# A change to a kernel

A Trainium2 kernel in raw Bass. Each change is traced through the code before it is run; then its result is given, and at the end why.

## The kernel

This version passes the check below. Parts that the changes do not touch are left out, as marked.

~~~python
import numpy as np
import concourse.bass as bass
from concourse import mybir
from contextlib import ExitStack
F32 = mybir.dt.float32
BF16 = mybir.dt.bfloat16
F16 = mybir.dt.float16
I32 = mybir.dt.int32
U8 = mybir.dt.uint8
ALU = mybir.AluOpType
ACT = mybir.ActivationFunctionType
AX = mybir.AxisListType
B, S, D = 4, 512, 128
KEYS = 77
H, HD = 16, 8
HD2 = 64
P = 128
TB = S // P
NT = B * TB
HK = H * KEYS
RG = 4
GK = H // RG * KEYS
CK = B * KEYS
NC = -(-HK // P)
LAST = HK - (NC - 1) * P
E = 8
# ... lines 27 to 30 left out
VE = HD + 1
HALF = 4
PIECES = 3
BANK = 512
NEG = -3.0e38
SEL = HID2 + J2 + J2 * D + 1
# ... lines 37 to 49 left out
X0, F0, X1, F1, X2, MLA, MOE, X3, F3 = range(9)
KV1 = 2
ROUNDS = {X0: 1, F0: 1, X1: 2, F1: 1, X2: 1, MLA: 2, MOE: 1, X3: 1, F3: 1}
# ... lines 53 to 55 left out
ROUND0 = {s: before(ROUNDS, s, KV1) + (KV1 if s == X1 else 0) for s in range(9)}
TURN0 = {s: before(TURNED, s, 1) + (1 if s == X1 else 0) + (B - 1 if s == X0 else 0) for s in range(9)}
X_NEW = {X0: NT, F0: NT, X1: NT, F1: 2 * B, X2: NT, MLA: B, MOE: NT * E, X3: NT, F3: B}
XNEW0 = {s: 2 + sum(X_NEW[i] for i in range(s)) for s in range(10)}
LAYER = {X0: 0, X1: 1, X2: 2, X3: 3}
KV_PS0 = {X0: 0, X1: 2, X2: 3, X3: 3 + H}
KV_SB0 = {X0: 0, X3: 3}
FOLD = {X0: 0, X3: 1}
# ... lines 64 to 69 stand in the diff
EARLY = 3
# ... lines 71 to 75 left out
UNITS, QUADS, WAYS = 2 * B, 4 * B, 4
# ... lines 77 to 80 left out
SIGNS = 96
# ... lines 82 to 87 stand in the diff
                                              ("turn", 4, -3, 0, QUADS), ("out", 8, 15, 0, UNITS),
# ... lines 89 to 105 left out
class Tile:
    def __init__(self, g, u, k):
        self.k = k
        self.n = k if g is None else g * u + k
        self.group = k // TB if g is None else (g + k // TB if u == TB else None)
    def slot(self, m):
        return self.k % m
# ... lines 113 to 128 left out
class Chain:
    def __init__(self, eng, sem, base=0):
        self.eng, self.sem, self.base, self.k = eng, sem, base, 0
    def link(self, ins):
        self.k += 1
# ... lines 134 to 140 stand in the diff
          ("1gw", E), ("1bo", D), ("below", P), ("lane", P), ("step", NT), ("tile", SLOTS),
# ... lines 142 to 157 left out
def build(nc, x_in, packed, w_ffn1, w_moe, w_mla, split2, w_ffn3, rope, mask1, mask3, normed1, sums1, out):
    ctx = ExitStack()
    with ctx:
        def sb(name, shape, dt=F32):
            return ctx.enter_context(nc.sbuf_tensor(name, shape, dt))
        def sem(name):
            return ctx.enter_context(nc.semaphore(name))
        W = sb("W", [P, PACKED])
        def w(name, rows=P):
            a, n = PLACE[name]
            return W[0:rows, a:a + n]
        x = sb("x", [P, NT, D])
        FT = sb("FT", [P, B * S])
# ... lines 171 to 174 left out
        KBD = sb("KBD", [P, B, HK])
        KBG = KBD[:, :, :].rearrange("p b n -> p (b n)")[:, 0:B * GK].rearrange("p (b n) -> p b n", b=B)
        VW = sb("VW", [P, B, NC, D])
        VBD = sb("VBD", [P, HK])
        att = sb("att", [P, 4, HK])
        PT = sb("PT", [P, 2, NC, P])
        C = sb("C", [P, B * HK])
        U = sb("U", [P, E * EXPERT])
        mask_u8 = sb("mask_u8", [P, NT * KEYS], U8)
        mask3_u8 = sb("mask3_u8", [P, CK], U8)
        identb = sb("identb", [P, P], BF16)
        cmaskb = sb("cmaskb", [P, HK], BF16)
        tg = sb("tg", [P, 8])
# ... lines 188 to 195 left out
        mx = sb("mx", [P, 2, H])
        rs = sb("rs", [P, 2, H])
        ri = sb("ri", [P, 2, H])
        rec = sb("rec", [P, TB, RG, 2])
# ... lines 200 to 211 left out
        VBD_at = (VBD[:, :], att[:, 3, :])
        VBD0_at = VBD_at + (C[:, HK:2 * HK], C[:, 2 * HK:3 * HK])
        KBD_flat = KBD[:, :, :].rearrange("p b n -> p (b n)")
        KBD_rows = KBD[:, :, :].rearrange("p b n -> p (b n)")
        kT_s = att[:, 0, 0:CK]
        vT_s = PT[:, 0, 0:4, :].rearrange("p c n -> p (c n)")[:, 0:CK]
# ... lines 218 to 226 left out
        sinT = U[:, 11264 + S:11264 + 2 * S]
# ... lines 228 to 235 stand in the diff
        PT_flat = PT[:, :, :, :].rearrange("p a c n -> p (a c n)")
        mask3_f = PT_flat[:, 0:CK]
# ... lines 238 to 260 left out
        W2M = U[:, E * HID2:2 * E * HID2].rearrange("p (e j d) -> p e j d", e=E, d=D)
# ... lines 262 to 268 stand in the diff
        unused = (C[:, 2 * B * S + S:2 * B * S + S + S // 2].bitcast(BF16), U[:, 8192 + S:8192 + S + S // 2].bitcast(BF16))
# ... lines 270 to 295 left out
        ps = ctx.enter_context(nc.psum_tensor("ps", [P, 8, BANK], F32))
# ... lines 297 to 302 left out
        s_stats, s_aggr, s_ve, s_rstd, s_xn = map(sem, ("stats_done", "aggregated", "var_eps", "rstd_done", "normed"))
        turned, turned_sb = sem("turned"), sem("turned_copied")
        x_new = sem("x_new")
        gate_chain, exp_gate = sem("gate_chain"), sem("exp_gate")
        router_ps = sem("router_ps")
        w_ready, wT_ps, wT_sb, wb_ps = sem("w_ready"), sem("wT_ps"), sem("wT_sb"), sem("wb_ps")
# ... lines 309 to 315 stand in the diff
        fold_ps, fold_act, fold_dve = sem("fold_ps"), sem("fold_act"), sem("fold_dve")
        ctx_sb = sem("ctx_projected")
        staged, scores, scores_read, rowmax, shifted = map(sem, ("q_staged", "scores", "scores_read", "rowmax", "shifted"))
        expd, rowsum, recip, probs, probsT_ps, probsT, attn_out = map(
            sem, ("exp_done", "rowsum", "recip", "probs", "probsT_ps", "probsT", "attn_out"))
# ... lines 321 to 336 stand in the diff
        lanes_set, entered, plan_ps = sem("lanes_set"), sem("entered"), sem("plan_ps")
# ... lines 338 to 341 left out
# ... lines 342 to 347 stand in the diff
                   (probsT, 3), (attn_out, 2)]
        def tiles_before(s):
            return LAYER[s] * NT
        def wait(eng, sm, value):
            if isinstance(value, int) and value <= 0:
                return
            eng.wait_ge(sm, value)
# ... lines 355 to 362 left out
        def batch(t, b):
            v = t[:, bass.ds(b, 1)]
            return v.rearrange("p b n -> p (b n)") if len(v.shape) == 3 else v.rearrange("p b c n -> p (b c n)")
        def heads(a):
            return a.rearrange("p (h k) -> p h k", k=KEYS)
        def by_group(a):
            return a.rearrange("p (g h k) -> p g h k", g=RG, k=KEYS)
        def group_scores(s):
            if s == X2:
                return heads(flat[:, 0:HK])
            return ps[:, 0:RG, 0:GK].rearrange("p g (h k) -> p g h k", k=KEYS)
        def over_group_keys(a):
            return a.rearrange("p (g h) -> p g h", g=RG).unsqueeze(3).to_broadcast([P, RG, H // RG, KEYS])
        SPLIT = H - 6
        def over_keys(a):
            return a.unsqueeze(2).to_broadcast([P, H, KEYS])
# ... lines 379 to 394 left out
        def read(name, n):
            return READS[name, n]
# ... lines 397 to 446 left out
            def stack(side, n):
                b, c = divmod(n, 4)
                sp.wait_ge((k_spilled, q_spilled)[side], 16 * (b + 1))
                for i in range(PIECES):
                    for j in range(PIECES):
                        at = HD * (PIECES * i + j)
                        src = split2[side, b, (i, j)[side], 32 * c:32 * c + 32, :].rearrange("(d g) n -> d g n", g=WAYS)
                        sp.dma_start((keys, queries)[side][at:at + HD, n % HOLD, :, :], src)\
                            .then_inc(stacked[n % HOLD], 16)
# ... lines 456 to 476 left out
        def _(pe):
# ... lines 478 to 524 left out
            def fold_values(s, wo, b):
                n = FOLD[s] * B + b
                pe.wait_ge(vbd, n + 1)
                pe.wait_ge(vw_sb, n + (3 if s == X0 else 1))
# ... lines 529 to 535 stand in the diff
            def keys_values(s, part=None):
                if s in (X0, X3):
# ... lines 538 to 540 left out
                    if part in (0, None):
# ... lines 542 to 550 stand in the diff
# ... lines 551 to 579 left out
            def cross(s):
                n0 = tiles_before(s)
                def score(t):
# ... lines 583 to 595 left out
                    else:
# ... lines 597 to 607 stand in the diff
                    if isinstance(t.n, int) and t.n == 0 and s in FOLD:
                        pe.wait_ge(vw_sb, (FOLD[s] + 1) * B + 1)
                    if s == X1 and t.n == 0:
                        pe.wait_ge(turned_sb, TURN0[X1] + 2 * B + 1)
                    for k in range(3):
# ... lines 613 to 619 left out
                        q.then_inc(probsT_ps, 1)
# ... lines 621 to 639 stand in the diff
# ... lines 640 to 643 left out
                    q.then_inc(attn_out, 1)
                if s != X2:
# ... lines 646 to 660 stand in the diff
                x0 = XNEW0[MOE]
# ... lines 662 to 675 left out
                for c in range(B):
                    pe.wait_ge(extra_read, read("rows", c))
                    up(c, 0)
                    for u in range(1, units):
# ... lines 680 to 685 left out
                        if c == 0 and u == 4:
# ... lines 687 to 692 stand in the diff
# ... lines 693 to 927 left out
            def score(step, way):
                n, g = divmod(step, WAYS)
                t, i = WAYS * step + way, TB - 1 - way
                if g == 0 and way == 0:
                    pe.wait_ge(stacked[n % HOLD], 16 * 2 * PIECES * PIECES * (n // HOLD + 1))
                wait(pe, qk_max, t - RINGS + 1)
                mm(ps[:, 2 * (t % RINGS), 0:(i + 1) * P], queries[0:STACK, n % HOLD, g, i * P:(i + 1) * P],
                   keys[0:STACK, n % HOLD, g, 0:(i + 1) * P], start=True, stop=True).then_inc(qk_ps, 1)
# ... lines 936 to 960 left out
            for k in STEPS:
# ... lines 962 to 972 left out
                if 0 <= k - LAG < TB * QUADS:
# ... lines 974 to 981 stand in the diff
# ... lines 982 to 994 left out
            def rotate(b):
                pe.wait_ge(q_sb, b + B + 1)
# ... lines 997 to 1020 stand in the diff
            pe.wait_ge(pol_sb, 1)
# ... lines 1022 to 1047 left out
        def _(act):
# ... lines 1049 to 1068 left out
            def fold_values(s, b):
                n = b + FOLD[s] * B
                act.wait_ge(vw_ps, n + (5 if s == X0 else 3))
                copy_vw(b, fold_bank(s, b)).then_inc(vw_sb, 1)
# ... lines 1073 to 1079 stand in the diff
                        act.wait_ge(kv_ps, KV_PS0[s] + 1)
# ... lines 1081 to 1087 stand in the diff
                            go(raw_rows[:, half * 4 * D:(half + 1) * 4 * D], ps[0:KEYS, 2 + half, :], ACT.Copy)
                        go(means_s, ps[:, 0, 0:D], ACT.Copy, scale=2.0 / D).then_inc(kv_sb, 1)
# ... lines 1090 to 1098 left out
            def cross(s, scale):
                n0 = tiles_before(s)
                k0 = 3 if s == X2 else 4
                def stage(t):
                    act.wait_ge(scores, t.n + n0 + 1)
                    q = FT[:, bass.ds(t.n * P, P)]
                    if s == X1:
                        go(qs[:, t.slot(2), :], q, ACT.Copy, scale=HD ** -0.5).then_inc(staged, 1)
                    else:
                        go(qs[:, t.slot(2), :], q, ACT.Copy).then_inc(staged, 1)
# ... lines 1109 to 1124 left out
                def evacuate(t):
                    act.wait_ge(attn_out, t.n + n0 + 1)
                    for k in range(3):
                        act.wait_ge(probsT_ps, t.n * 3 + 3 * n0 + k + 7)
                        if k < 2:
                            go(PT[:, t.slot(2), 4 * k:4 * k + 4, :].rearrange("p c n -> p (c n)"), ps[:, k0 + k, :],
                               ACT.Copy).then_inc(probsT, 1)
# ... lines 1132 to 1140 stand in the diff
                        act.wait_ge(turned_sb, TURN0[X1] + 2 * B + 1)
                if s == X0:
                    return stage, evacuate, exponent
                if s == X1:
                    def stage_next(t):
                        if not isinstance(t.n, int) or t.n >= 2:
# ... lines 1147 to 1161 stand in the diff
            def copy_wT(n):
                act.wait_ge(wT_ps, n + 1)
                go(wT_s, ps[:, 2, 0:P], ACT.Copy).then_inc(wT_sb, 1)
            def hidden():
                units = E * J2
                for c in range(B):
                    for u in range(units):
# ... lines 1169 to 1171 left out
                        if c == 0 and u == 4:
# ... lines 1173 to 1178 stand in the diff
            def routed():
# ... lines 1180 to 1194 left out
                def weigh(j):
                    act.wait_ge(out_ps, j + 1)
                    act.wait_ge(weight_set, j + 1)
                    if j >= SENT:
                        act.wait_ge(sent[j % SENT], 16 * (j // SENT))
                    go(result[:, j % SENT, :], ps[:, 6 + j % 2, 0:D], ACT.Copy, scale=weight[:, j % RING:j % RING + 1])\
                        .then_inc(out_sb, 1)
# ... lines 1202 to 1394 left out
            def exponent(step, j):
                n, g = divmod(step, WAYS)
                t = WAYS * step + j
                if g == 0 and j == 0:
                    wait(act, pv_ps, n - 1)
                act.wait_ge(kq_ps, t + 1)
                go(probabilities(n, g)[:, j * S:j * S + S - j * P], ps[:, 2 * (t % RINGS) + 1, 0:S - j * P], ACT.Exp)\
                    .then_inc(kq_exp, 1)
            for k in STEPS:
# ... lines 1404 to 1415 left out
                if now:
                    exponent(k, 2)
# ... lines 1418 to 1425 stand in the diff
# ... lines 1426 to 1428 left out
                go(xT_at[b % 2], ps[:, 7 if b % 2 == 0 else 3, :], ACT.Copy).then_inc(turned_sb, 1)
# ... lines 1430 to 1450 stand in the diff
                turned_copy(F3, b, 0, [(FT[:, cols(b)], None, None)])
            act.wait_ge(pol, 1)
# ... lines 1453 to 1467 left out
        def _(pool):
# ... lines 1469 to 1487 left out
            def cross(s):
                n0 = tiles_before(s)
                def normalize(t):
                    pool.wait_ge(recip, t.n + n0 + 1)
# ... lines 1492 to 1497 stand in the diff
            pool.wait_ge(kv_sb, KV_SB0[X0] + 2)
# ... lines 1499 to 1636 left out
            for k in STEPS:
# ... lines 1638 to 1649 left out
                if rest == 0 and 0 <= n < B - 1:
# ... lines 1651 to 1675 stand in the diff
            v = nc.vector
# ... lines 1677 to 1709 left out
            def rows_of(t, b):
                return lambda i: t[:, b * TB + i, :]
# ... lines 1712 to 1743 left out
            def cross(s):
# ... lines 1745 to 1794 left out
                def update(t):
                    dve.wait_ge(attn_out, t.n + n0 + 3)
# ... lines 1797 to 1812 stand in the diff
# ... lines 1813 to 1897 left out
            def experts():
# ... lines 1899 to 1901 left out
                for c in range(B):
                    for e in range(E):
# ... lines 1904 to 1914 left out
                        if c == 0 and e == 5:
# ... lines 1916 to 1921 stand in the diff
                        if c >= 1 and e == 4:
                            normed_x3(c - 1)
            def mix_and_moments(b):
                xb, yb = x[:, b * TB:(b + 1) * TB, :], y[:, b * TB:(b + 1) * TB, :]
                stt(xb, yb, tg[:, 6:7], xb, ALU.mult, ALU.add).then_inc(x_mixed, 1)
                dve.wait_ge(x_mixed, b + 1)
# ... lines 1928 to 1945 stand in the diff
# ... lines 1946 to 2056 left out
            v.tensor_copy(identb[:, :], w("ident")).then_inc(bf_done, 1)
# ... lines 2058 to 2080 left out
            def add_experts(t):
# ... lines 2082 to 2088 left out
                m.then_inc(e0_added, 1)
            def add_scaled(t):
# ... lines 2091 to 2097 stand in the diff
                else:
                    dve.wait_ge(x_new, XNEW0[F0] + TB)
# ... lines 2100 to 2174 left out
            def beside(name, n):
                if name == "out":
                    b, c = divmod(n, 2)
# ... lines 2178 to 2185 stand in the diff
                elif name == "write":
# ... lines 2187 to 2215 left out
            rows_for_experts(B - 1)
# ... lines 2217 to 2223 stand in the diff
                roping.link(tt(rope_b, ps[:, 7 if b == B - 1 else 4 + b % 2, :], sinT, ALU.mult))
                tt(FT[:, cols(b)], rope_a, rope_b, ALU.add).then_inc(roped, 1)
                dve.wait_ge(roped, b + 1)
            rope3(0)
# ... lines 2228 to 2234 stand in the diff
            moments_of_x(F3, EARLY)
            for b in range(B):
                normed(ROUND0[F3] + b, None, rows_of(x, b), rows_of(y, b), b)
            for b in range(B):
                yb = y[:, b * TB:(b + 1) * TB, :]
                dve.wait_ge(turned, TURN0[F3] + b + 2)
# ... lines 2241 to 2247 stand in the diff
            c.link(tt(G3[:, 0, :, :], lg, of(w("bp2")), ALU.add))
# ... lines 2249 to 2271 left out
def _rows(v, n=P):
    out = np.zeros((P, v.size), v.dtype)
    out[:n] = v
    return out
# ... lines 2276 to 2279 left out
def _pack(i):
    f = np.float32
    ident = np.eye(P, dtype=f)
    rot = np.zeros((P, P), f)
# ... lines 2284 to 2288 left out
    two = lambda a: a.reshape(8, P, D).transpose(1, 0, 2).reshape(P, 8 * D)
# ... lines 2290 to 2295 stand in the diff
        "ctxT": i["ctx_1024"].reshape(CK, D).T,
# ... lines 2297 to 2318 left out
        "mwo": i["L2_ffn_Wo"], "mg": np.stack([i["L2_ffn_g1"], i["L2_ffn_g2"]], 1), "mgw": i["L2_ffn_gate_w"],
# ... lines 2320 to 2326 stand in the diff
    order = [n for items in GROUPS.values() for n, _ in items]
    for n in order:
        assert v[n].shape == (P, PLACE[n][1]), (n, v[n].shape)
    return np.ascontiguousarray(np.concatenate([v[n] for n in order], 1))
# ... lines 2331 to 2333 left out
    at = np.array([HD * h + r // WAYS % HD for r, h in enumerate(head_of)])
# ... lines 2335 to 2385 left out
~~~

## The check

Each version is built for the chip and then run in the instruction-level simulator with its race detector on. The run must end, and the outputs must be finite and agree with the reference within bounds. A version can fail by a data race, a semaphore race, a deadlock, NaN or inf, wrong values, a read of memory that it has not written, or a refusal by the build. The simulator fills memory that was never written with NaN and refuses most reads of bytes that still belong to an earlier tile. The race detector takes semaphore waits and drains, with what follows from them, as order. Queue order serves between TensorE's matmuls and transposes, except in the row-tile case below; on another engine it does not order a compute instruction's write after an earlier compute instruction's read, whatever the distance. It also counts as data races, when nothing orders them, two engines on one PSUM bank and 32-partition quadrant, reads included; two matmuls from different row tiles of one tiling mode into one bank and quadrant; and two Pool instructions in which different Q7 cores both read or both write the same 16 partitions, the cores being counted from each operand's start partition. A wait on an engine's compute instruction covers its earlier compute instructions. Most reads of SBUF or PSUM bytes last written under another tensor's name are refused, padding included.

## Change 1, to the kernel above

~~~diff
--- before.py
+++ after.py
@@ -64,6 +64,7 @@
 KEYED = {X0: 0, X1: 1, X3: 2}
 SHARES = [(h, r, min(KEYS, r + P - (h * KEYS + r) % P)) for h in range(H)
           for r in (0, P - h * KEYS % P) if r < KEYS]
+E0_LINKS = NT * (HALF - 1)
 WARM = {MLA: 8, F3: 6}
 FOLDS = 3 * H
 BY_DVE = FOLDS // 3
@@ -82,6 +83,9 @@
 STACK = PIECES * PIECES * HD
 PROB = 3 * S + P
 VROW = H * 2 * VE
+PART = ((0, 116), (116, 115), (231, KEYS))
+HELD = ((0, 0), (0, 1), (1, 1), (1, 2), (2, 3))
+VWIDE = 2 * len(HELD) + 1
 VCOLS = TB * VROW + 2 * (16 - VE)
 def extra(k):
     for name, every, offset, first, count in (("keys", 16, -20, 1, B), ("queries", 16, -18, 1, B), ("values", 16, -6, 0, B),
@@ -134,7 +138,7 @@
         ins.then_inc(self.sem, 1)
         self.eng.wait_ge(self.sem, self.base + self.k)
 GROUPS = {
-    "a": [("ident", P), ("hm", H), ("hg", H // RG), ("desc", E), ("gates", 8), ("ctxT", CK),
+    "a": [("ident", P), ("hm", H), ("hg", H // RG), ("hk", len(HELD)), ("desc", E), ("gates", 8), ("ctxT", CK),
           ("0wq", D), ("0wk", D), ("0wv", D), ("0wo", D), ("0b", 3), ("0bo", D)],
     "k": [("1wq", D), ("1wkv", 2 * D), ("1gb", 4), ("1gv", 2 * D)],
     "b": [("0we", E * D), ("0eb", D), ("0rw", E), ("0rb", E),
@@ -228,8 +232,7 @@
         W1E = U[:, :].rearrange("p (e n) -> p e n", e=E)
         KBD_flat = KBD[:, :, :].rearrange("p b n -> p (b n)")
         VW_flat = VW[:, :, :, :].rearrange("p b c n -> p (b c n)")
-        k3_s, v3_s, kA_s, kB_s = (KBD_flat[:, 3 * HK + k * CK:3 * HK + (k + 1) * CK] for k in range(4))
-        VBD3_at = VBD_at + (KBD_flat[:, HK:2 * HK], KBD_flat[:, 2 * HK:3 * HK])
+        k3_s, kA_s, kB_s = (KBD_flat[:, 3 * HK + k * CK:3 * HK + (k + 1) * CK] for k in range(3))
         xn1 = KBD_flat[:, 0:NT * ROW].rearrange("p (t d) -> p t d", d=ROW)
         kv_rows = [KBD_flat[0:KEYS, 2100 + r * TB * D:2100 + (r + 1) * TB * D].rearrange("p (t d) -> p t d", d=D)
                    for r in range(KV1)]
@@ -262,7 +265,18 @@
         W3F = U[:, 4096:4096 + E * SEL].rearrange("p (e n) -> p e n", e=E)
         mneg = C[:, 0:NT * KEYS].rearrange("p (t k) -> p t k", k=KEYS)
         rope_a, rope_b = PT[:, 0, 4:8, :].rearrange("p c n -> p (c n)"), PT[:, 1, 0:4, :].rearrange("p c n -> p (c n)")
-        nb3 = C[:, 0:B * HK // 2].bitcast(BF16).rearrange("p (b n) -> p b n", b=B)
+        VH = VW_flat[:, 0:B * 3 * P].rearrange("p (b j g r) -> p b j g r", b=B, j=3, r=32)
+        OH = VW_flat[:, 1536:1536 + B * 3 * 32].rearrange("p (b j r) -> p b j r", b=B, j=3)
+        bias_h = VW_flat[:, 1920:2048]
+        taken_h = VW_flat[:, 2048:2048 + 2 * P].rearrange("p (a n) -> p a n", a=2)
+        weighed_h = VW_flat[:, 2304:2304 + 2 * P].rearrange("p (a n) -> p a n", a=2)
+        over_sum = VW_flat[:, 2560:2560 + P]
+        PH = PT_flat[:, 0:3 * RG * P].rearrange("p (c n) -> p c n", n=P)
+        ctx3 = att[:, 3, 0:B * 3 * KEYS].rearrange("p (b i k) -> p b i k", b=B, i=3)
+        seen3 = C[:, 2048:2048 + B * 3 * KEYS].rearrange("p (b i k) -> p b i k", b=B, i=3)
+        seen, hidden_keys = VBD[:, 0:CK], VBD[:, CK:2 * CK]
+        per_batch = VBD[:, 2 * CK:2 * CK + 8 * B].rearrange("p (k b) -> p k b", b=B)
+        even = VBD[:, 2 * CK + 8 * B:2 * CK + 8 * B + 32]
         c_s = C[:, 0:B * S]
         o_s = C[:, B * S:2 * B * S].rearrange("p (t d) -> p t d", d=D)
         oT_s = C[:, 2 * B * S:2 * B * S + S]
@@ -309,7 +323,7 @@
         wb_added, wb_sb = sem("wb_added"), sem("wb_sb")
         q_ps, q_sb = sem("q_ps"), sem("q_sb")
         side_ps, side_sb, offset_set = sem("side_ps"), sem("side_sb"), sem("offset_set")
-        rot_ps, rope_chain, roped = sem("rot_ps"), sem("rope_chain"), sem("roped")
+        rot_ps, roped = sem("rot_ps"), sem("roped")
         y_set, tables_set, scratch = sem("y_set"), sem("tables_set"), sem("scratch")
         kv_ps, kv_sb, kv_chain = sem("kv_ps"), sem("kv_sb"), sem("kv_chain")
         kbd, vbd, vw_ps, vw_sb, vw_bo = map(sem, ("kbd_done", "vbd_done", "vw_ps", "vw_sb", "vw_bo"))
@@ -321,16 +335,16 @@
         mla_ps, mla_sb, zeros_set, ones_set, mask_set = map(sem, ("mla_ps", "mla_sb", "zeros_set", "ones_set", "mask_set"))
         extra_ps, extra_read = sem("extra_ps"), sem("extra_read")
         qk_ps, qk_max, kq_ps, kq_exp = map(sem, ("qk_ps", "qk_max", "kq_ps", "kq_exp"))
-        diag_set, pv_ps, oT_sb, m_rec = map(sem, ("diag_set", "pv_ps", "oT_sb", "m_rec"))
+        diag_set, pv_ps, oT_sb = map(sem, ("diag_set", "pv_ps", "oT_sb"))
         first_ps, k_flat, q_flat, k_chain, q_chain, k_split, q_split = map(
             sem, ("first_ps", "k_flat", "q_flat", "k_chain", "q_chain", "k_split", "q_split"))
         k_spilled, q_spilled, rows_zero, nm_chain, nm_split, neg_set = map(
             sem, ("k_spilled", "q_spilled", "rows_zero", "nm_chain", "nm_split", "neg_set"))
         stacked = [sem(f"stacked{r}") for r in range(HOLD)]
-        e0_ps, e0_scaled, e0_added, e0_pair, e0_half, e0_chain = map(
-            sem, ("e0_ps", "e0_scaled", "e0_added", "e0_pair", "e0_half", "e0_chain"))
+        e0_ps, e0_scaled, e0_added, e0_pair, e0_half, dve_chain = map(
+            sem, ("e0_ps", "e0_scaled", "e0_added", "e0_pair", "e0_half", "dve_chain"))
         up_ps, silu, gated, down_ps = map(sem, ("up_ps", "silu", "gated", "down_ps"))
-        pol, pol_sb, sel_done, sel_chain = sem("pol"), sem("pol_sb"), sem("sel_done"), sem("sel_chain")
+        pol, pol_sb, sel_done = sem("pol"), sem("pol_sb"), sem("sel_done")
         h3_ps, h3_sb, r3_ps, r3_sb, o3_ps = map(sem, ("h3_ps", "h3_sb", "r3_ps", "r3_sb", "o3_ps"))
         stored, x_mixed = sem("stored"), sem("x_mixed")
         rank_chain, counted, rank_ps, rows_set = sem("rank_chain"), sem("counted"), sem("rank_ps"), sem("rows_set")
@@ -342,6 +356,7 @@
         gi_ps, silu1, gated1, out_ps, out_sb = sem("gi_ps"), sem("silu1"), sem("gated1"), sem("out_ps"), sem("out_sb")
         sent = [sem(f"sent{r}") for r in range(SENT)]
         sum_made = sem("sum_made")
+        cross_ps, cross_taken, x_biased = map(sem, ("cross_ps", "cross_taken", "x_biased"))
         rows_in = [sem(f"rows_in{b}") for b in range(B)]
         CREDITS = [(turned, B), (turned_sb, B), (q_ps, B - 1), (q_sb, B - 1), (vw_ps, 4), (vw_sb, 3), (up_ps, 2), (silu, 2), (down_ps, 4),
                    (x_new, 2), (scores, 2), (scores_read, 1), (shifted, 1), (expd, 2), (probs, 2), (probsT_ps, 6),
@@ -529,7 +544,7 @@
                 for c in range(NC):
                     m = P if c < NC - 1 else LAST
                     to = ps[0:m, fold_bank(s, b) + c // 4, (c % 4) * D:(c % 4 + 1) * D]
-                    t = mm(to, (VBD_at if s == X0 else VBD3_at)[b][:, c * P:c * P + m], wo, start=True, stop=c > 0)
+                    t = mm(to, VBD_at[b][:, c * P:c * P + m], wo, start=True, stop=c > 0)
                     if c == 0:
                         t = mm(to, ident, w(f"{LAYER[s]}bo"), start=False, stop=True)
                 t.then_inc(vw_ps, 1)
@@ -542,9 +557,10 @@
                         mm(ps[:, k0, 0:CK], w(f"{l}wk"), w("ctxT"), start=True, stop=True).then_inc(kv_ps, 1)
                     if part in (1, None):
                         mm(ps[:, k0 + 1, 0:CK], w(f"{l}wv"), w("ctxT"), start=True, stop=True).then_inc(kv_ps, 1)
-                    if part in (2, None):
+                    if part is None:
                         pe.wait_ge(kv_sb, KV_SB0[s] + 2)
                     if part == 2:
+                        pe.wait_ge(kv_sb, KV_SB0[s] + 1)
                         mm(ps[:, 2, 0:CK], w("rot"), k3_s, start=True, stop=True).then_inc(kv_ps, 1)
                 elif s == X1:
                     pe.wait_ge(ld["k"], 16)
@@ -597,11 +613,7 @@
                         for g in range(RG):
                             rows = slice(32 * g, 32 * g + 32)
                             m = mm(ps[:, g, 0:GK], qs[rows, t.slot(2), :], batch(KBG, t.group)[rows, :],
-                                   start=True, stop=s != X3)
-                        if s == X3:
-                            for g in range(RG):
-                                m = mm(ps[:, g, 0:GK], identb[:, :], batch(nb3, t.group)[:, g * GK:(g + 1) * GK],
-                                       start=False, stop=True)
+                                   start=True, stop=True)
                     m.then_inc(scores, 1)
                 def turn_probs(t):
                     pe.wait_ge(probs, t.n + n0 + 3)
@@ -621,19 +633,11 @@
                 def late_fold(t):
                     if s == X1 and t.n + 2 < B:
                         turn_q1(t.n + 2)
-                    if s == X3 and t.n == 0:
-                        rotate(B - 1)
-                        pe.wait_ge(roped, B - 1)
-                        pe.wait_ge(q_sb, 2 * B)
-                    if s == X3 and t.n + 2 < B:
-                        fold_values(s, w(f"{LAYER[s]}wo"), t.n + 2)
                 def product(t):
                     if s == X0 and t.n in (0, 2 * TB, 3 * TB):
                         pe.wait_ge(side_sb, side_piece(PARTS * (t.n // TB - 1) - 1) + 1 if t.n else side_query(3) + 1)
                     if s == X1 and t.n == 0:
                         pe.wait_ge(values_in, 16 * len(SHARES))
-                    if s == X3 and t.n == 0:
-                        pe.wait_ge(roped, B)
                     pe.wait_ge(x_new, t.n + XNEW0[s] - (1 if s == X2 else 0))
                     for k in range(3):
                         pe.wait_ge(probsT, t.n * 3 + 3 * n0 + k + 4)
@@ -646,15 +650,72 @@
                     pe.wait_ge(kbd, KEYED[s] + 1)
                 if s == X2:
                     pe.wait_ge(vw_bo, 1)
-                elif s == X3:
-                    pe.wait_ge(vw_sb, FOLD[s] * B + 3)
-                if s == X2:
                     pe.wait_ge(bf_done, 2)
-                if s == X3:
-                    pe.wait_ge(tables_set, 4)
                 if s == X0:
                     return score, product, turn_probs
                 skewed_loop(pe, [(score, 0), (late_fold, 0), (product, 3), (turn_probs, 2)], NT, TB if s == X2 else NT)
+            def head_values():
+                pe.wait_ge(extra_read, read("route", B - 1))
+                pe.wait_ge(tables_set, 6)
+                pe.wait_ge(kv_chain, 5)
+                for j, (a, m) in enumerate(PART):
+                    for b in range(B):
+                        t = mm(ps[0:m, (3, 6, 7)[j], b * P:(b + 1) * P], ctx3[:, b, :, :].rearrange("p i k -> p (i k)")[:, a % 231:a % 231 + m],
+                               w("3wv"), start=True, stop=True)
+                    t.then_inc(vw_ps, 1)
+                for b in range(B):
+                    for j, (a, m) in enumerate(PART):
+                        at = (3 * b + j) * 32
+                        mm(ps[0:m, 2, at:at + 32], seen3[:, b, :, :].rearrange("p i k -> p (i k)")[:, a % 231:a % 231 + m],
+                           even[:, :], start=True, stop=True)
+                to = ps[:, 2, 3 * P:4 * P]
+                mm(to, w("3b")[:, 2:3].to_broadcast([P, P]), w("3wo"), start=True, stop=False)
+                mm(to, ident, w("3bo"), start=False, stop=True).then_inc(vw_ps, 1)
+            def headwise(s, wo):
+                n0, m0 = tiles_before(s), 0
+                def score(t):
+                    pe.wait_ge(shifted, n0 + t + 1)
+                    if t % TB == 0:
+                        pe.wait_ge(roped, t // TB + 1)
+                    for g in range(RG):
+                        rows = slice(32 * g, 32 * g + 32)
+                        m = mm(ps[:, g, 0:GK], FT[rows, t * P:(t + 1) * P], KBG[rows, t // TB, :], start=True, stop=True)
+                    m.then_inc(scores, 1)
+                def output(t):
+                    pe.wait_ge(probs, n0 + t + 3)
+                    mm(ps[:, 7, 2 * P:3 * P], weighed_h[:, t % 2, :], wo, start=True, stop=True).then_inc(cross_ps, 1)
+                def turn_exp(t):
+                    pe.wait_ge(expd, n0 + t + 3)
+                    for j, (a, m) in enumerate(PART):
+                        pe.wait_ge(probsT, 3 * (n0 + t) + j + 1)
+                        for g in range(RG):
+                            q = pe.transpose(ps[0:m, 4 + j, g * P:(g + 1) * P],
+                                             att[:, 2 + t % 2, g * GK + a:g * GK + a + m], ident)
+                        q.then_inc(probsT_ps, 1)
+                def weigh(t):
+                    wait(pe, cross_taken, m0 + t)
+                    for j, (a, m) in enumerate(PART):
+                        pe.wait_ge(probsT, 3 * (n0 + t) + j + 4)
+                        for g in range(RG):
+                            mm(ps[32 * g:32 * g + 32, 7, 0:P], VH[0:m, t // TB, j, g, :], PH[0:m, RG * j + g, :],
+                               start=(j == 0), stop=(j == 2))
+                        for g in range(RG):
+                            q = mm(ps[32 * g:32 * g + 32, 7, P:2 * P], OH[0:m, t // TB, j, :], PH[0:m, RG * j + g, :],
+                                   start=False, stop=(j == 2))
+                    q.then_inc(attn_out, 1)
+                pe.wait_ge(kbd, KEYED[s] + 1)
+                for k in range(NT + 3):
+                    if k < NT:
+                        score(k)
+                    if k == 0:
+                        rotate(B - 1)
+                    if 0 <= k - 3 < NT:
+                        output(k - 3)
+                    if 0 <= k - 2 < NT:
+                        turn_exp(k - 2)
+                        if k == 2:
+                            pe.wait_ge(roped, B)
+                        weigh(k - 2)
             def experts():
                 units = E * J2
                 per = E * TB
@@ -687,6 +748,8 @@
                             beside("rows", B - 1)
                         if c == 0 and u == 6:
                             beside("route", B - 1)
+                        if c == 2 and u == 4:
+                            head_values()
                     down(c, units - 1)
             def project2(us):
                 pe.wait_ge(ld["c"], 16)
@@ -974,8 +1037,8 @@
                     weigh(*divmod(k - LAG, TB))
                 if extra(k) is not None:
                     beside(*extra(k))
-                if k in (16 * B + 7, 16 * B + 8):
-                    keys_values(X3, k - 16 * B - 7)
+                if k == 16 * B + 7:
+                    keys_values(X3, 0)
                 if ahead:
                     score(k + LEAD, 3)
                 if now:
@@ -997,24 +1060,21 @@
                 wait(pe, roped, b - 1)
                 mm(ps[:, 7 if b == B - 1 else 4 + b % 2, :], w("rot"), FT[:, b * S:(b + 1) * S], start=True, stop=True)\
                     .then_inc(rot_ps, 1)
-            pe.wait_ge(extra_read, read("route", B - 1))
+            pe.wait_ge(vw_sb, VWIDE + B + 3)
             turn_x3(0)
             turn_x3(1)
             q3(0)
-            pe.wait_ge(kv_chain, 5)
-            fold_values(X3, w("3wo"), 0)
             starts(pe, X3)
             rotate(0)
             q3(1)
             turn_x3(2)
             rotate(1)
-            fold_values(X3, w("3wo"), 1)
             q3(2)
             turn_x3(3)
             rotate(2)
             q3(3)
             pe.wait_ge(turned_sb, TURN0[X3] + B + 1)
-            cross(X3)
+            headwise(X3, w("3wo"))
             prepare(F3, None)
             pe.wait_ge(turned_sb, TURN0[F3] + B + 1)
             mm(ps[:, 6, 0:B], w("wp1"), FT[:, S - 1:B * S:S], start=True, stop=True).then_inc(pol, 1)
@@ -1073,7 +1133,7 @@
             def keys_values(s, part=None):
                 if s in (X0, X3):
                     b_ = w(f"{LAYER[s]}b")
-                    k_to, v_to = (kT_s, vT_s) if s == X0 else (k3_s, v3_s)
+                    k_to = kT_s if s == X0 else k3_s
                     k0 = 0 if s == X0 else 2
                     act.wait_ge(*((ld["a"], 16) if s == X0 else (ld["e"], 32)))
                     if part in (0, None):
@@ -1081,7 +1141,7 @@
                         go(k_to, ps[:, k0, 0:CK], ACT.Identity, bias=b_[:, 1:2]).then_inc(kv_sb, 1)
                     if part in (1, None):
                         act.wait_ge(kv_ps, KV_PS0[s] + 2)
-                        go(v_to, ps[:, k0 + 1, 0:CK], ACT.Identity, bias=b_[:, 2:3]).then_inc(kv_sb, 1)
+                        go(vT_s, ps[:, k0 + 1, 0:CK], ACT.Identity, bias=b_[:, 2:3]).then_inc(kv_sb, 1)
                     if s == X0:
                         act.wait_ge(kv_ps, KV_PS0[X1] + 1)
                         for half in range(2):
@@ -1132,9 +1192,6 @@
                         else:
                             go(PT[:, t.slot(2), 8, :], ps[:, k0 + 2, 0:P], ACT.Copy)
                             go(PT[0:LAST, t.slot(2), 9, :], ps[0:LAST, k0 + 2, P:2 * P], ACT.Copy).then_inc(probsT, 1)
-                def late_fold(t):
-                    if s == X3 and isinstance(t.n, int) and t.n + 2 < B:
-                        fold_values(s, t.n + 2)
                 def last_queries(t):
                     if isinstance(t.n, int) and t.n == 1:
                         queries1(B - 1)
@@ -1147,15 +1204,50 @@
                             stage(t)
                     steps = [(stage_next, -1), (evacuate, 3), (exponent, 1), (last_queries, 0)]
                     return stage, lambda: skewed_loop(act, steps, NT, TB)
-                def stage_last(t):
-                    if isinstance(t.n, int) and t.n == TB - 1:
+                skewed_loop(act, [(stage, 0), (evacuate, 3), (exponent, 1)], NT, TB)
+            def head_values(n):
+                act.wait_ge(vbd, B + 1)
+                if n == VWIDE - 1:
+                    act.wait_ge(vw_ps, B + 8)
+                    go(bias_h, ps[:, 2, 3 * P:4 * P], ACT.Copy, scale=tg[:, 3:4]).then_inc(vw_sb, 1)
+                    return
+                (j, i), pair = HELD[n % len(HELD)], n % len(HELD)
+                m, mine = PART[j][1], slice(i * HD, (i + 1) * HD)
+                if n < len(HELD):
+                    act.wait_ge(vw_ps, B + 5 + j)
+                    go(VH[0:m, :, j, :, mine], ps[0:m, (3, 6, 7)[j], :].rearrange("p (b g r) -> p b g r", b=B, g=RG)[:, :, :, mine],
+                       ACT.Copy, scale=w("hk", m)[:, pair:pair + 1]).then_inc(vw_sb, 1)
+                else:
+                    act.wait_ge(vw_ps, B + 8)
+                    go(OH[0:m, :, j, mine], ps[0:m, 2, 0:3 * P].rearrange("p (b j r) -> p b j r", b=B, j=3)[:, :, j, 0:HD],
+                       ACT.Copy, scale=w("hk", m)[:, pair:pair + 1]).then_inc(vw_sb, 1)
+            def headwise(s, scale):
+                n0, m0 = tiles_before(s), 0
+                def exponent(t):
+                    act.wait_ge(shifted, n0 + t + 2)
+                    act.wait_ge(probsT_ps, 3 * (n0 + t) + 3)
+                    go(att[:, 2 + t % 2, :], att[:, t % 2, :], ACT.Exp, scale=scale).then_inc(expd, 1)
+                def take(t):
+                    act.wait_ge(cross_ps, m0 + t + 1)
+                    if t >= 2:
+                        act.wait_ge(x_new, XNEW0[s] + t - 1)
+                    go(taken_h[:, t % 2, :], ps[:, 7, 2 * P:3 * P], ACT.Copy, scale=tg[:, LAYER[s]:LAYER[s] + 1])\
+                        .then_inc(cross_taken, 1)
+                def copy_turned(t):
+                    act.wait_ge(attn_out, n0 + t + 2)
+                    for j, (a, m) in enumerate(PART):
+                        act.wait_ge(probsT_ps, 3 * (n0 + t) + j + 7)
+                        go(PH[0:m, RG * j:RG * (j + 1), :].rearrange("p c n -> p (c n)"), ps[0:m, 4 + j, :], ACT.Copy)\
+                            .then_inc(probsT, 1)
+                for k in range(NT + 3):
+                    if k == 2:
                         act.wait_ge(roped, B)
-                    if not isinstance(t.n, int) or t.n >= 2:
-                        stage(t)
-                if s == X3:
-                    steps = [(stage_last, -1), (evacuate, 3), (exponent, 1), (late_fold, 0)]
-                    return stage, lambda: skewed_loop(act, steps, NT, TB)
-                skewed_loop(act, [(stage, 0), (evacuate, 3), (exponent, 1)], NT, TB)
+                    if 0 <= k - 1 < NT:
+                        exponent(k - 1)
+                    if 0 <= k - 3 < NT:
+                        take(k - 3)
+                    if 0 <= k - 2 < NT:
+                        copy_turned(k - 2)
             def gate_exp(n, chain, src, dst):
                 act.wait_ge(gate_chain, chain)
                 go(dst, src, ACT.Exp).then_inc(exp_gate, 1)
@@ -1173,6 +1265,8 @@
                             beside("rows", B - 1)
                         if c == 0 and u == 9:
                             gate_exp_moe(1)
+                        if 6 <= (c - 2) * units + u < 6 + VWIDE:
+                            head_values((c - 2) * units + u - 6)
             def gate_exp_moe(half):
                 at = half_of_tiles[half]
                 gate_exp(2 + half, TOP1 + TOP2 + 11 + 17 * half, GM[:, 10, at, 0:1], GM[:, 11, at, 0:1])
@@ -1418,8 +1512,8 @@
                     exponent(k, 3)
                 if k == 60:
                     gate_exp_moe(0)
-                if k in (16 * B + 7, 16 * B + 9):
-                    keys_values(X3, (k - 16 * B - 7) // 2)
+                if k == 16 * B + 7:
+                    keys_values(X3, 0)
             hidden()
             go(hp_s[:, :], w("gates")[:, 0:B], ACT.Exp)
             def turned_x3(b):
@@ -1430,21 +1524,15 @@
             def queries3(b):
                 act.wait_ge(q_ps, 2 * B + b + 1)
                 go(FT[:, cols(b)], ps[:, 6, :], ACT.Identity, bias=w("3b")[:, 0:1]).then_inc(q_sb, 1)
-            stage3, last_cross = cross(X3, HD ** -0.5)
             turned_x3(0)
             turned_x3(1)
             queries3(0)
-            fold_values(X3, 0)
             queries3(1)
             turned_x3(2)
-            fold_values(X3, 1)
             queries3(2)
-            act.wait_ge(roped, 1)
-            stage3(Tile(None, TB, 0))
             turned_x3(3)
             queries3(3)
-            stage3(Tile(None, TB, 1))
-            last_cross()
+            headwise(X3, HD ** -0.5)
             starts(act, F3)
             go(hp_s[:, :], w("gates")[:, 0:B], ACT.Gelu)
             for b in range(B):
@@ -1492,6 +1580,21 @@
                     p = heads(att[:, 2 + t.slot(2), :])
                     tt(p, p, over_keys(ri[:, t.slot(2), :]), ALU.mult).then_inc(probs, 1)
                 skewed_loop(pool, [(normalize, 0)], NT, TB)
+            def headwise(s):
+                m0 = 0
+                pool.wait_ge(vw_sb, VWIDE + B + 3)
+                pool.wait_ge(s_xn, TB * (ROUND0[s] + B))
+                def add_bias(t):
+                    tt(x[:, t, :], x[:, t, :], bias_h, ALU.add).then_inc(x_biased, 1)
+                def update(t):
+                    pool.wait_ge(x_biased, m0 + t + 1)
+                    pool.wait_ge(cross_taken, m0 + t + 1)
+                    tt(x[:, t, :], x[:, t, :], taken_h[:, t % 2, :], ALU.add).then_inc(x_new, 1)
+                for k in range(NT + 1):
+                    if k < NT:
+                        add_bias(k)
+                    if k >= 1:
+                        update(k - 1)
             pool.wait_ge(ld["a"], 16)
             root(ROUND0[X0], 0)
             pool.wait_ge(s_xn, TB)
@@ -1651,25 +1754,20 @@
                     root(ROUND0[MOE] + n, n)
             root(ROUND0[MOE] + B - 1, B - 1)
             starts(pool, MOE)
-            pool.wait_ge(w_ready, 4)
-            pool.wait_ge(kv_sb, KV_SB0[X3] + 2)
-            for b in range(B):
-                tt(heads(VBD3_at[b]), v3_s[:, b * KEYS:(b + 1) * KEYS].unsqueeze(1).to_broadcast([P, H, KEYS]),
-                   over_keys(w("hm")), ALU.mult).then_inc(vbd, 1)
+            pool.memset(VW_flat[:, 0:1920], 0.0).then_inc(vbd, 1)
+            pool.memset(even[:, :], 1.0 / P).then_inc(tables_set, 1)
             pool.wait_ge(ld["e"], 32)
-            for b in range(B):
-                t = pool.tensor_scalar(heads(nb3[:, b, :]),
-                                       mask3_u8[:, b * KEYS:(b + 1) * KEYS].unsqueeze(1).to_broadcast([P, H, KEYS]),
-                                       -NEG, NEG, ALU.mult, ALU.add)
-            t.then_inc(tables_set, 1)
-            pool.wait_ge(kv_chain, 7)
+            pool.wait_ge(kv_chain, 17)
+            per_key = lambda a: a.rearrange("p (b k) -> p b k", k=KEYS).unsqueeze(2).to_broadcast([P, B, 3, KEYS])
+            tt(ctx3[:, :, :, :], per_key(w("ctxT")), per_key(seen), ALU.mult).then_inc(tables_set, 1)
+            pool.tensor_copy(seen3[:, :, :, :], per_key(seen)).then_inc(tables_set, 1)
             for b in range(B):
                 t = tt(KBG[:, b, :].rearrange("p (h k) -> p h k", k=KEYS),
                        k3_s[:, b * KEYS:(b + 1) * KEYS].unsqueeze(1).to_broadcast([P, H // RG, KEYS]),
                        w("hg").unsqueeze(2).to_broadcast([P, H // RG, KEYS]), ALU.mult)
             t.then_inc(kbd, 1)
             roots(X3)
-            cross(X3)
+            headwise(X3)
             roots(F3)
         @block.vector
         def _(dve):
@@ -1797,16 +1895,42 @@
                     xt = x[:, bass.ds(t.n, 1), :].rearrange("p t d -> p (t d)")
                     stt(xt, attended(s, t), tg[:, LAYER[s]:LAYER[s] + 1], xt, ALU.mult, ALU.add)\
                         .then_inc(x_new, 1)
-                def last_rope(t):
-                    if s == X3 and isinstance(t.n, int) and t.n == 0:
-                        rope3(B - 1)
                 if s == X1:
                     steps = [(add_to_scores, 0), (largest, 0), (total, 1), (invert, 1), (shift, 0)]
                 elif s == X2:
                     steps = [(add_to_scores, 0), (total, 1), (largest, 0), (invert, 1), (shift, 0)]
                 else:
                     steps = [(largest, 0), (shift, 0), (total, 1), (invert, 1)]
-                skewed_loop(dve, steps + [(last_rope, 0), (update, 3), (early_moments, 3)], NT, TB)
+                skewed_loop(dve, steps + [(update, 3), (early_moments, 3)], NT, TB)
+            def headwise(s):
+                n0, m0 = tiles_before(s), 0
+                def largest(t):
+                    dve.wait_ge(scores, n0 + t + 3)
+                    v.tensor_reduce(mx[:, t % 2, :].rearrange("p (g h) -> p g h", g=RG), group_scores(s), AX.X, ALU.max)\
+                        .then_inc(rowmax, 1)
+                def shift(t):
+                    dve.wait_ge(rowmax, n0 + t + 1)
+                    dve.wait_ge(expd, n0 + t + 1)
+                    tt(by_group(att[:, t % 2, :]), group_scores(s), over_group_keys(mx[:, t % 2, :]), ALU.subtract)\
+                        .then_inc(shifted, 1)
+                def divide(t):
+                    dve.wait_ge(attn_out, n0 + t + 3)
+                    wait(dve, cross_ps, m0 + t - 1)
+                    v.reciprocal(over_sum, ps[:, 7, P:2 * P]).then_inc(recip, 1)
+                    dve.wait_ge(recip, n0 + t + 1)
+                    tt(weighed_h[:, t % 2, :], ps[:, 7, 0:P], over_sum, ALU.mult).then_inc(probs, 1)
+                for k in range(NT + 2):
+                    if k < NT:
+                        largest(k)
+                        shift(k)
+                    if k == 0:
+                        rope3(B - 1)
+                    if 0 <= k - 2 < NT:
+                        divide(k - 2)
+                    if k >= TB * B - B + 2 and k - (NT - TB + 2) < EARLY:
+                        b = k - (NT - TB + 2)
+                        dve.wait_ge(x_new, XNEW0[s] + (b + 1) * TB)
+                        moments(ROUND0[s + 1] + b, rows_of(x, b), b)
             def gate(s, n, base, tanh):
                 c = Chain(dve, gate_chain, base)
                 g = lambda k: G[:, k, :, :]
@@ -1916,6 +2040,8 @@
                             weigh_experts(1)
                         if c == 0 and e == 6:
                             rope_keys()
+                        if c == 1 and e == 2:
+                            fill_keys()
                         if c >= 1 and e == 1:
                             dve.wait_ge(x_new, c * per + x0)
                             mix_and_moments(c - 1)
@@ -1928,18 +2054,34 @@
                 moments(ROUND0[X3] + b, rows_of(x, b), b)
             def normed_x3(b):
                 normed(ROUND0[X3] + b, None, rows_of(x, b), lambda i: xn3_at[b][:, i, :], b)
+            key_chain = Chain(dve, kv_chain, 2)
             def rope_keys():
                 dve.wait_ge(ld["e"], 32)
                 dve.wait_ge(ld["rope"], 16)
-                dve.wait_ge(kv_ps, KV_PS0[X3] + 3)
-                c = Chain(dve, kv_chain, 2)
+                dve.wait_ge(kv_ps, KV_PS0[X3] + 2)
+                c = key_chain
                 perb = lambda a: a.rearrange("p (b k) -> p b k", k=KEYS)
                 table = lambda a: a[:, 0:KEYS].unsqueeze(1).to_broadcast([P, B, KEYS])
-                c.link(v.tensor_copy(mask3_f[:, :], mask3_u8[:, :]))
+                c.link(v.tensor_copy(seen, mask3_u8[:, :]))
                 c.link(tt(perb(kA_s), perb(k3_s), table(cosT), ALU.mult))
                 c.link(tt(perb(kB_s), perb(ps[:, 2, 0:CK]), table(sinT), ALU.mult))
                 c.link(tt(kA_s, kA_s, kB_s, ALU.add))
-                c.link(tt(k3_s, kA_s, mask3_f[:, :], ALU.mult))
+                c.link(tt(k3_s, kA_s, seen, ALU.mult))
+                c.link(v.tensor_reduce(per_batch[:, 0, :], perb(seen), AX.X, ALU.add))
+            def fill_keys():
+                c = key_chain
+                perb = lambda a: a.rearrange("p (b k) -> p b k", k=KEYS)
+                over = lambda k: per_batch[:, k, :].unsqueeze(2).to_broadcast([P, B, KEYS])
+                c.link(v.tensor_reduce(per_batch[:, 1, :], perb(k3_s), AX.X, ALU.add))
+                c.link(ts(per_batch[:, 2, :], per_batch[:, 0, :], 1.0, None, ALU.max))
+                c.link(v.reciprocal(per_batch[:, 3, :], per_batch[:, 2, :]))
+                c.link(tt(per_batch[:, 4, :], per_batch[:, 1, :], per_batch[:, 3, :], ALU.mult))
+                c.link(ts(hidden_keys, seen, -1.0, 1.0, ALU.mult, ALU.add))
+                c.link(tt(perb(hidden_keys), perb(hidden_keys), over(4), ALU.mult))
+                c.link(tt(k3_s, k3_s, hidden_keys, ALU.add))
+                c.link(ts(per_batch[:, 5, :], per_batch[:, 0, :], 0.0, None, ALU.is_equal))
+                c.link(tt(perb(seen), perb(seen), over(5), ALU.add))
+                assert c.k == 15, c.k
             def dispatch():
                 c = Chain(dve, rank_chain)
                 both = G[:, 5:9:3, :, :]
@@ -2091,7 +2233,7 @@
                 dve.wait_ge(e0_half, t + 1)
                 dve.wait_ge(e0_added, t + 1)
                 tt(x[:, t, :], x[:, t, :], hsum[:, t % 2, :], ALU.add).then_inc(x_new, 1)
-            c = Chain(dve, e0_chain)
+            c = Chain(dve, dve_chain)
             for t in range(NT + 1):
                 if t < NT:
                     add_experts(t)
@@ -2178,8 +2320,8 @@
                     dve.wait_ge(extra_ps, put(name, n))
                     o = ps[:, 7, :].rearrange("p (i g r) -> p i g r", i=TB, g=WAYS)[:, :, :, 0:2 * VE]\
                         .rearrange("p i g (m d) -> p i g m d", m=2)
-                    v.reciprocal(rec[:, :, :, :].unsqueeze(4), o[:, :, :, :, HD:VE]).then_inc(m_rec, 1)
-                    dve.wait_ge(m_rec, n + 1)
+                    v.reciprocal(rec[:, :, :, :].unsqueeze(4), o[:, :, :, :, HD:VE]).then_inc(dve_chain, 1)
+                    dve.wait_ge(dve_chain, E0_LINKS + n + 1)
                     half = o_s[:, b * TB:(b + 1) * TB, c * (D // 2):(c + 1) * (D // 2)]
                     tt(half.rearrange("p i (g m d) -> p i g m d", g=WAYS, m=2), o[:, :, :, :, 0:HD],
                        rec[:, :, :, :].unsqueeze(4).to_broadcast([P, TB, WAYS, 2, HD]), ALU.mult).then_inc(extra_read, 1)
@@ -2217,7 +2359,7 @@
             experts()
             starts(dve, X3)
             mix_and_moments(B - 1)
-            roping = Chain(dve, rope_chain)
+            roping = Chain(dve, dve_chain, E0_LINKS + UNITS)
             def rope3(b):
                 dve.wait_ge(rot_ps, b + 1)
                 roping.link(tt(rope_a, FT[:, cols(b)], cosT, ALU.mult))
@@ -2228,7 +2370,7 @@
             normed_x3(B - 1)
             rope3(1)
             rope3(2)
-            cross(X3)
+            headwise(X3)
             starts(dve, F3)
             ts(bo3[:, :], w("3fbo"), 0.3, None, ALU.mult).then_inc(y_set, 1)
             dve.wait_ge(y_set, 1)
@@ -2241,7 +2383,7 @@
                 tt(yb, yb, bo3[:, :].unsqueeze(1).to_broadcast([P, TB, D]), ALU.add).then_inc(y_set, 1)
             dve.wait_ge(y_set, B + 1)
             dve.wait_ge(pol, 2)
-            c = Chain(dve, sel_chain)
+            c = Chain(dve, dve_chain, E0_LINKS + UNITS + 2 * B)
             lg = ps[:, 7, 0:B * E].rearrange("p (b e) -> p b e", e=E)
             of = lambda a: a.unsqueeze(1).to_broadcast([P, B, E])
             one = lambda k: G3[:, 3, :, k:k + 1]
@@ -2290,6 +2432,7 @@
     v = {
         "ident": ident,
         "hg": (np.arange(P)[:, None] // HD % (H // RG) == np.arange(H // RG)[None, :]).astype(f),
+        "hk": np.stack([(a + np.arange(P)) // KEYS == i for (a, _), i in ((PART[j], i) for j, i in HELD)], 1).astype(f),
         "hm": (np.arange(P)[:, None] // HD == np.arange(H)[None, :]).astype(f),
         "desc": np.tile(np.arange(E, 0, -1, dtype=f), (P, 1)),
         "gates": _rows(np.concatenate([i["g_xattn"], i["g_ffn"]])),
@@ -2320,7 +2463,7 @@
         "mcm": diag,
         "3wq": i["L3_xattn_w_q"], "3wk": i["L3_xattn_w_k"], "3wv": i["L3_xattn_w_v"], "3wo": i["L3_xattn_w_o"],
         "3b": np.stack([i["L3_xattn_b_q"], i["L3_xattn_b_k"], i["L3_xattn_b_v"]], 1),
-        "3bo": _rows(i["L3_xattn_b_o"], KEYS), "rot": rot,
+        "3bo": _rows(i["L3_xattn_b_o"]), "rot": rot,
         "wp1": i["L3_ffn_Wp1"], "bp1": i["L3_ffn_bp1"][:, None], "wp2": i["L3_ffn_Wp2"], "bp2": _rows(i["L3_ffn_bp2"]),
         "3fwo": i["L3_ffn_Wo"], "3fbo": _rows(i["L3_ffn_bo"]),
     }
~~~

### Trace

1. The diff by hunk.
 - Constants: `E0_LINKS`, `PART`, `HELD` (5 pairs), `VWIDE` = 11; packed group "a" gains "hk".
 - Views: `v3_s`, `VBD3_at` and `nb3` go. `VH`, `OH`, `bias_h`, `taken_h`, `weighed_h`, `over_sum` come in VW; `PH` in PT; `ctx3` in att[3]; `seen3` in C; `seen`, `hidden_keys`, `per_batch`, `even` in VBD.
 - Semaphores: `rope_chain`, `m_rec` and `sel_chain` merge into `dve_chain`; `cross_ps`, `cross_taken`, `x_biased` are new.
 - PE: `fold_values` always takes `VBD_at`; `head_values` uses banks 2, 3, 6, 7 and `vw_ps`; `headwise` uses banks 0-3, 4-6, 7; the X3 folds go.
 - ACT: `head_values(n)` waits `vw_ps` and raises `vw_sb`; `headwise` is new.
 - Pool: a VW memset raises `vbd`; `tables_set` gets three increments; `headwise` updates x.
 - DVE: `rope_keys` has 6 links, `fill_keys` 9; `headwise` is new.
 - Host: "hk" is added and "3bo" is filled on all rows.

2. Key chain. `key_chain` has base 2. `rope_keys` links copy, mul, mul, add, mul, reduce, which is 6. `fill_keys` links reduce, max, reciprocal, mul, ts, mul, add, is_equal, add, which is 9. The total is 15, as the assert says, so `kv_chain` ends at 17 and `pool.wait_ge(kv_chain, 17)` is met. PE's `kv_chain, 5` is the third link, the read of bank 2. This closes.

3. `tables_set`. The old PE wait was 4, after one increment by the `nb3` fill, so 3 came before. Now `even` gives 4, `ctx3` 5, `seen3` 6, and PE waits for 6. This closes.

4. X3 rings, with credits scores 2, shifted 1, expd 2, probs 2, probsT_ps 6, probsT 3, attn_out 2. With t = 0, DVE waits `scores` n0+3, the first X3 score. PE `score(1)` waits `shifted` n0+2, that is shift(0). ACT `exponent(2)` rewrites att slot 2 after `probsT_ps` 3(n0+2)+3 = 3n0+9, which is 6 credits plus tile 0's three. `copy_turned(1)` waits `attn_out` n0+3, weigh(0). Each count matches.

5. Bank 7 has three users. `weigh(t)` waits `cross_taken` t, so take(t-1) has read. `divide(t)` waits for `attn_out` of t; `output(t)` waits for `probs` of t; `take(t)` waits for `cross_ps` t+1. No two overlap. `rotate(B - 1)` also writes bank 7 and rope3 reads it, and `weigh(0)` follows `pe.wait_ge(roped, B)`. The first group into each quadrant clears bits by start at j = 0; the denominator columns P:2P then overwrite because their bits are clear, the rule of the Trainium skill's PSUM page. This closes.

6. `PH` is PT_flat 0:1536 and overlaps `rope_a` (512:1024) and `rope_b` (1280:1792). ACT waits `roped` B at k = 2 before the first `copy_turned`. rope3(B-1) comes at k = 0 on DVE and needs only rotate(B-1), which PE issues at k = 0. No cycle here.

7. `vw_ps` and `vw_sb`: what do they hold when X3's part starts? Credits are 4 and 3. In X0, ACT waits `vw_ps` n + 5, so n = 0 is the first increment above 4. How many X0 folds run? PE indexes `VBD_at[b]` for X0, and `VBD_at = (VBD[:, :], att[:, 3, :])` has two entries, so only b = 0 and 1 can go through `fold_values`. The wait in `product` on `side_sb` for tiles 0, 2*TB and 3*TB fits batches 2 and 3 being made by the side pieces. That gives `vw_ps` 4 + 2 = 6 and `vw_sb` 3 + 2 = 5.

8. The X0 call sites are left out, so the 6 is tested against the passing X3 code. There ACT waited `vw_ps` n + 3 with n = 4 + b: 7, 8, 9, 10. PE's X3 folds gave exactly four increments. A base below 6 would have hung at 10. A base of 7 or more would have let ACT's fold 0 read PSUM before PE wrote it: ACT's preceding `queries3(0)` waits only on `q_ps`, raised before PE's `fold_values(X3, ..., 0)`. That is a data race, and the passing code has none. So the base is 6. For `vw_sb` the old PE waits agree: 5 for the first fold, `FOLD[s] * B + 3` = 7 after two folds, and (1+1)*4+1 = 9 after all four, each exact with base 5. The X0 wait `(FOLD[s] + 1) * B + 1` = 5 is exact too.

9. New increments by PE `head_values`: one per part j = 0, 1, 2 and one after the bias matmuls, four in all. `vw_ps` passes 7, 8, 9 and stops at 10. No other changed line raises it; `fold_values(X3, ...)` is removed everywhere.

10. New waits by ACT `head_values(n)`. n = 0 has j = 0 and waits B + 5 + 0 = 9: met, though only after all three parts. n = 1 is the same. n = 2 and 3 have j = 1 and wait 10: met by the bias increment. n = 4 has j = 2 and waits B + 5 + 2 = 11, but the semaphore stands at 10. Could a later increment lift it? PE runs no `vw_ps` instruction after `head_values`, so the wait never ends. The later waits of `B + 8` = 12 would fail the same way.

11. What stands behind it: `vw_sb` reaches 5 + 4 = 9, while PE waits `vw_sb` for `VWIDE + B + 3` = 11 + 7 = 18 before `turn_x3(0)`. Even all eleven copies would give 16. Pool's `headwise` waits for 18 too. The offsets B+5, B+8 and B+3 all assume four X0 folds where two are counted.

12. Other waits near it. `vbd`: the old first X3 fold waited n + 1 = 5, four came in X0, and the memset is the fifth, so `act.wait_ge(vbd, B + 1)` is met. `dve_chain`: the bases add E0_LINKS, UNITS and 2*B (two linked muls for each of 4 ropes), in DVE order. `kv_ps` for X3 is now +1 and +2, as DVE waits. Bank use inside `up` and `down` during `head_values` is in lines left out.

13. Weighing. The ring protocol in `headwise` and the key fill hold. The semaphore base for `vw_ps` is off by two, so ACT stalls inside `hidden()` at n = 4 on every schedule and the other engines starve behind it. The remaining doubt is the unprinted X0 call sites, yet both the two-entry tuple and the old waits give 6. The forecast is a hang.

Verdict before the run: it deadlocks (chance of passing: 10 in 100).

### Result

The version deadlocked.

~~~text
DeadlockException: Deadlock detected!
simulate(): machine quiescent with 28 timeline(s) still parked — deadlock:
  The program has branches, so an instruction said to be still to come may never run.
  Core 0: ACT is stuck at I-9359 (Activation, kernel.py:1218): vw_ps (Sem146) is 10 and must be >= 11. Everything found on this core that adds to it has run; SP I-56 (EventSemaphore) is the last in program order.
  Core 0: PE is stuck at I-5617 (Matmult, kernel.py:734): silu (Sem203) is 45 and must be >= 46. ACT I-9362 (Activation, kernel.py:1263) would add 1, but comes 2 instructio
~~~

## Trying a fix

Steps 7 to 11 already found this: `vw_ps (Sem146) is 10 and must be >= 11` is ACT at `head_values(4)`, whose `B + 5 + j` with j = 2 assumes two X0 folds too many. PE waiting for `silu` 46 starves behind it; its line is cut. The offsets `B + 8` and both `VWIDE + B + 3` carry the same slip.

~~~diff
--- before.py
+++ after.py
@@ -1061,5 +1061,5 @@
                 mm(ps[:, 7 if b == B - 1 else 4 + b % 2, :], w("rot"), FT[:, b * S:(b + 1) * S], start=True, stop=True)\
                     .then_inc(rot_ps, 1)
-            pe.wait_ge(vw_sb, VWIDE + B + 3)
+            pe.wait_ge(vw_sb, VWIDE + B + 1)
             turn_x3(0)
             turn_x3(1)
@@ -1209,5 +1209,5 @@
                 act.wait_ge(vbd, B + 1)
                 if n == VWIDE - 1:
-                    act.wait_ge(vw_ps, B + 8)
+                    act.wait_ge(vw_ps, B + 6)
                     go(bias_h, ps[:, 2, 3 * P:4 * P], ACT.Copy, scale=tg[:, 3:4]).then_inc(vw_sb, 1)
                     return
@@ -1215,9 +1215,9 @@
                 m, mine = PART[j][1], slice(i * HD, (i + 1) * HD)
                 if n < len(HELD):
-                    act.wait_ge(vw_ps, B + 5 + j)
+                    act.wait_ge(vw_ps, B + 3 + j)
                     go(VH[0:m, :, j, :, mine], ps[0:m, (3, 6, 7)[j], :].rearrange("p (b g r) -> p b g r", b=B, g=RG)[:, :, :, mine],
                        ACT.Copy, scale=w("hk", m)[:, pair:pair + 1]).then_inc(vw_sb, 1)
                 else:
-                    act.wait_ge(vw_ps, B + 8)
+                    act.wait_ge(vw_ps, B + 6)
                     go(OH[0:m, :, j, mine], ps[0:m, 2, 0:3 * P].rearrange("p (b j r) -> p b j r", b=B, j=3)[:, :, j, 0:HD],
                        ACT.Copy, scale=w("hk", m)[:, pair:pair + 1]).then_inc(vw_sb, 1)
@@ -1583,5 +1583,5 @@
             def headwise(s):
                 m0 = 0
-                pool.wait_ge(vw_sb, VWIDE + B + 3)
+                pool.wait_ge(vw_sb, VWIDE + B + 1)
                 pool.wait_ge(s_xn, TB * (ROUND0[s] + B))
                 def add_bias(t):
~~~

PE raises `vw_ps` from 6 to 7, 8, 9 for the three parts and 10 for the bias, which the new waits 7 + j and 10 match exactly. ACT's eleven copies lift `vw_sb` from 5 to 16, the new bound on PE and Pool, so no wait is too early. What the hang may have hidden is a bank conflict or memory reuse around `head_values` in lines left out; the printed `headwise` counts close, so a pass is likely. Chance of passing: 77 in 100.

The patched version stopped with an error in the simulator.

~~~text
RuntimeError: I-5876: start=False matmul into ps outside an open accumulation group in that PSUM bank (none started, already stopped, or the data belongs to another group): missing start=True?
~~~

### A second try, on top of the first

The run shows the first fault gone and one behind it: ACT no longer stops in `head_values`, and a matmul, `I-5876`, is refused. The message gives no line; of the printed matmuls with `start=False` past the old stop at `I-5617`, those in PE's `weigh` likely are the ones. There the value matmuls open a group per quadrant of bank 7 at j = 0 and close it with `stop=(j == 2)`. The denominator matmuls never open one: all have `start=False`, so at j = 2 they come after the close, and throughout they lean on another group's start. Step 5 checked only the written-bits. Simply giving them a start at j = 0 would clear the values' bits in the same quadrant. Each quadrant has to finish its values before its denominators start, each with its own start and stop.

~~~diff
--- before.py
+++ after.py
@@ -697,10 +697,11 @@
                     for j, (a, m) in enumerate(PART):
                         pe.wait_ge(probsT, 3 * (n0 + t) + j + 4)
-                        for g in range(RG):
+                    for g in range(RG):
+                        for j, (a, m) in enumerate(PART):
                             mm(ps[32 * g:32 * g + 32, 7, 0:P], VH[0:m, t // TB, j, g, :], PH[0:m, RG * j + g, :],
                                start=(j == 0), stop=(j == 2))
-                        for g in range(RG):
+                        for j, (a, m) in enumerate(PART):
                             q = mm(ps[32 * g:32 * g + 32, 7, P:2 * P], OH[0:m, t // TB, j, :], PH[0:m, RG * j + g, :],
-                                   start=False, stop=(j == 2))
+                                   start=(j == 0), stop=(j == 2))
                     q.then_inc(attn_out, 1)
                 pe.wait_ge(kbd, KEYED[s] + 1)
~~~

Every `start=False` matmul now directly follows its own group's start in the same bank and quadrant. The denominators' start clears bits only; the finished values keep their data and nothing adds to them later. The three `probsT` waits still precede the reads of `PH`, and `attn_out` rises once, on the last matmul. The remaining risk is that `I-5876` lies in a left-out line, or that a memory overlap or wrong value shows later. Chance of passing: 77 in 100.

The patched version passed the check.

The pass confirms that the refusal came from `weigh`, the only lines changed. The reorder cures it but over-orders: no matmul of `weigh` now starts before all three copies into `PH`, so that overlap is lost. "Each quadrant has to finish its values" is too strong: by the message's rule, `stop=False` on the values might have kept one group open for the denominators in the old order. No run tested the `vw_sb` waits alone, nor was the patched version run on a chip.

## Why change 1 failed

Two rules decide. A wait above a semaphore's final value never ends; the message and the code's count give it. Before the change PE's four X3 folds matched ACT's four waits, 7 to 10. A chip would hang too: the Trainium skill's page on debugging hangs lists unsatisfiable semaphore waits as a cause. That was not run.

The second fault, hidden by the stall, falls under the simulator's rule for accumulation: as the message puts it, a matmul with `start=False` was issued outside an open accumulation group in that PSUM bank. The value matmuls closed theirs with `stop=(j == 2)` before the last denominators. The message does not say which matmul of `weigh` was refused, and the patch also ends the denominators' use of the values' start at j = 0 and 1, so the pass does not tell these two apart. The old X3 `score` matmuls kept the rule, each bank's group being opened and then stopped by its own last matmul.

This part is the simulator's bookkeeping. By the Trainium skill's PSUM page the last-matmul flag has no observable effect on trn2, and clear bits make the first denominators overwrite, so the old order should have summed rightly there. That too was not run.

The trace in hindsight. For the stall, steps 7 to 10 decided it: base 6, four increments, final value 10, first unmet wait 11 at n = 4. Steps 7 and 8 rested on X0 call sites that are left out and inferred the base from the two entries of `VBD_at` and the old X3 waits; the reported value bears it out. The second miscount in the code, which step 11 rightly found, 18 against 16 on `vw_sb`, was not reported, and the first try mended it as well.

Step 5 decided too early. It weighed the order of bank 7's users and the written-bits, but not the `stop` flags of the two sets of matmuls that share a quadrant, so its "This closes" did not hold for the check. The forecast named the hang, and the refusal showed only behind it. The pass agrees with the ring counts of step 4 and the counts of steps 2, 3 and 12, as the patched version keeps them.

To carry over. When a change replaces the producers of a semaphore that is counted across layers, add up the credits, the earlier layers' real increments and the new ones, and compare that total with every new absolute wait. A layer with B batches may have raised it fewer than B times, as the two X0 folds did here. Where two sets of matmuls share a bank and quadrant, follow the `stop` flags in issue order as well as the `start` flags.
